# A change to a kernel

A Trainium2 kernel in Tile. Each change is traced through the code before it is run; then its result is given, and at the end why.

## The inputs

From the reference program:

~~~python
kernel_name = 'mk_conv_preact_d2_conv_nchw8_5b6c1f'
def setup_inputs(seed: int = 0):
    np.random.seed(seed)
    _w = jnp.asarray
    def _rec_inputs():
        import jax
        import jax.numpy as jnp
        _gk = jax.random.key(seed)
        x = 0.4999 + 0.2886 * jax.random.normal(jax.random.fold_in(_gk, 1), (32, 8, 256, 256), jnp.float32)
        return x
    x = _rec_inputs()
    def _L0_conv_setup():
        import jax, jax.numpy as jnp
        import numpy as np
        B, C_IN, C_OUT, HID, H, W = (32, 8, 8, 128, 256, 256)
        R, EPS, BETA, STEPS = (3.9, 0.3, 0.15, 15)
        GATE_HID = 8
        def _conv(x, w, b=None, groups=1):
            kh, kw = (w.shape[-2], w.shape[-1])
            y = jax.lax.conv_general_dilated(x, w, window_strides=(1, 1), padding=[(kh // 2, kh // 2), (kw // 2, kw // 2)], dimension_numbers=('NCHW', 'OIHW', 'NCHW'), feature_group_count=groups)
            if b is not None:
                y = y + b[None, :, None, None]
            return y
        key = jax.random.key(seed)
        ks = jax.random.split(key, 10)
        x = jax.random.uniform(ks[0], (B, C_IN, H, W), dtype=jnp.float32)
        K_raw = jnp.abs(jax.random.uniform(ks[1], (C_OUT, 1, 3, 3), dtype=jnp.float32))
        K_local = K_raw / K_raw.sum(axis=(-1, -2), keepdims=True)
        s = 0.05
        Wp = jax.random.normal(ks[2], (HID, C_IN, 3, 3), dtype=jnp.float32) * s
        bp = jax.random.normal(ks[3], (HID,), dtype=jnp.float32) * s
        Wu = jax.random.normal(ks[4], (C_OUT, HID, 1, 1), dtype=jnp.float32) * s
        bu = jax.random.normal(ks[5], (C_OUT,), dtype=jnp.float32) * s
        gate_in = C_IN + 2 * C_OUT
        Wg1 = jax.random.normal(ks[6], (GATE_HID, gate_in, 3, 3), dtype=jnp.float32) * s
        bg1 = jax.random.normal(ks[7], (GATE_HID,), dtype=jnp.float32) * s
        Wg2 = jax.random.normal(ks[8], (C_OUT, GATE_HID, 1, 1), dtype=jnp.float32) * s
        bg2 = jax.random.normal(ks[9], (C_OUT,), dtype=jnp.float32) * s
        return dict(x=x, K_local=K_local, Wp=Wp, bp=bp, Wu=Wu, bu=bu, Wg1=Wg1, bg1=bg1, Wg2=Wg2, bg2=bg2)
    _L0_conv_all = _L0_conv_setup()
    _L0_conv_in = {k: v for k, v in _L0_conv_all.items() if k in ('K_local', 'Wp', 'bp', 'Wu', 'bu', 'Wg1', 'bg1', 'Wg2', 'bg2', )}
    del _L0_conv_all
    def _L1_conv_setup():
        import jax
        import jax.numpy as jnp
        from jax import lax
        import numpy as np
        MAX_Q = 127.0
        def _quantize(v, scale):
            return jnp.clip(jnp.round(v * scale), -MAX_Q, MAX_Q)
        key = jax.random.key(seed)
        kx, kw, kb = jax.random.split(key, 3)
        x = jax.random.normal(kx, (32, 8, 384, 384), dtype=jnp.float32)
        weight = jax.random.normal(kw, (8, 8, 3, 3), dtype=jnp.float32) * 0.1
        bias = jax.random.normal(kb, (8,), dtype=jnp.float32) * 0.01
        return {'x': x, 'weight': weight, 'bias': bias}
    _L1_conv_all = _L1_conv_setup()
    _L1_conv_in = {k: v for k, v in _L1_conv_all.items() if k in ('weight', 'bias', )}
    del _L1_conv_all
    return {
        "x": x,
        "L0_conv_K_local": _L0_conv_in["K_local"],
        "L0_conv_Wp": _L0_conv_in["Wp"],
        "L0_conv_bp": _L0_conv_in["bp"],
        "L0_conv_Wu": _L0_conv_in["Wu"],
        "L0_conv_bu": _L0_conv_in["bu"],
        "L0_conv_Wg1": _L0_conv_in["Wg1"],
        "L0_conv_bg1": _L0_conv_in["bg1"],
        "L0_conv_Wg2": _L0_conv_in["Wg2"],
        "L0_conv_bg2": _L0_conv_in["bg2"],
        "L1_conv_weight": _L1_conv_in["weight"],
        "L1_conv_bias": _L1_conv_in["bias"],
    }
~~~

## The kernel

This version passes the check below. Parts that the changes do not touch are left out, as marked.

~~~python
from contextlib import ExitStack
import numpy as np
import concourse.bass as bass
import concourse.tile as tile
from concourse import mybir
from concourse._compat import with_exitstack
F32 = mybir.dt.float32
BF16 = mybir.dt.bfloat16
F32R = mybir.dt.float32r
AF = mybir.ActivationFunctionType
ALU = mybir.AluOpType
AX = mybir.AxisListType
DRAM = bass.MemoryType.DRAM
PSUM = bass.MemoryType.PSUM
P = 128
C = 8
H = W = 256
HID = 128
R_CML, EPS_CML, BETA, STEPS = 3.9, 0.3, 0.15, 15
GN_EPS = 1e-5
MAX_Q = 127.0
ROUND = 1.5 * 2.0**23
NB = 19
STEP = 14
PW = W + 2
PROWS = 268
ROW = 2 * C * PW
R4 = 32
NT = 9
TSTEP = 28
NJ = W // 4
GB = 4
NBUF = 3 * GB
FLOOR = -1.0e12
K_M, K_A, K_B, K_MASK, K_JUNK, K_GRP = 0, 384, 512, 640, 644, 646
K_COLS = 650
def _constants():
# ... lines 38 to 41 left out
    n = 2 * H * W
    same = (c[:, None] // 2) == (c[None, :] // 2)
    mask_a = (r >= 1) & (r <= 14)
    mask_b = (r >= 1) & (r <= 4)
    k[:, K_A : K_A + P] = same * mask_a[:, None] * (18.0 * W / n)
    k[:, K_B : K_B + P] = same * mask_b[:, None] * (1.0 * W / n)
    k[:, K_MASK + 0] = mask_a
    k[:, K_MASK + 1] = mask_b
# ... lines 50 to 54 left out
    for g in range(4):
        k[:, K_GRP + g] = c // 2 == g
    return k
def _patches(kl):
    q, r = np.arange(P) // R4, 2 * (np.arange(P) % 16) + np.arange(P) // 16 % 2
    dq, ky = q[:, None] - q[None, :], r[:, None] - r[None, :] + 1
    upper = (q >= 2)[:, None] & np.ones((P, P), bool)
    kxs = [dq + 2, dq, np.where(upper, dq - 2, dq + 4)]
    out, centre = np.zeros((P, kl.shape[0], 3, P), np.float32), np.zeros((P, 3, P), np.float32)
    for i, kx in enumerate(kxs):
        ok = (kx >= 0) & (kx <= 2) & (ky >= 0) & (ky <= 2)
        for c in range(kl.shape[0]):
            out[:, c, i, :] = np.where(ok, kl[c][ky.clip(0, 2), kx.clip(0, 2)], 0.0)
        centre[:, i, :] = (kx == 1) & (ky == 1)
    return out, centre
@with_exitstack
def kernel_body(
# ... lines 72 to 85 left out
):
    nc = tc.nc
    B = x.shape[0]
    V, S, G, T = nc.vector, nc.scalar, nc.gpsimd, nc.tensor
    def dram_ap(t, offset, dims):
        return bass.AP(t.tensor, t.offset + offset, dims)
    cp = ctx.enter_context(tc.tile_pool(name="const", bufs=1))
    dp = ctx.enter_context(tc.tile_pool(name="scratch", bufs=1, space=DRAM))
    masks = cp.tile([P, 4], F32, name="masks")
    sel_a = cp.tile([P, P], F32, name="sel_a")
    sel_b = cp.tile([P, P], F32, name="sel_b")
    avg = cp.tile([P, P], F32, name="avg")
    mhalf = cp.tile([P, 4], F32, name="mhalf")
    lw = cp.tile([P, C, 3, P], F32, name="lw")
    junk = cp.tile([P, 2], F32, name="junk")
    grp = cp.tile([P, 4], F32, name="grp")
    mean_x = cp.tile([P, B, 4], F32, name="mean_x")
    rstd_x = cp.tile([P, B, 4], F32, name="rstd_x")
    gw = cp.tile([P, 9, P], F32, name="gw")
    gw2 = cp.tile([P, P], F32, name="gw2")
    qw = cp.tile([P, 3, P], BF16, name="qw")
    wp_hi = cp.tile([P, 3, HID], F32R, name="wp_hi")
    wp_lo = cp.tile([P, 3, HID], F32R, name="wp_lo")
    wu_z = cp.tile([HID, 56], F32, name="wu_z")
    bp_sb = cp.tile([P, 1], F32, name="bp_sb")
    bv = cp.tile([P, 4], F32, name="bv")
    sw = cp.tile([P, 1], F32, name="sw")
    mean_y = cp.tile([P, B], F32, name="mean_y")
    rstd_y = cp.tile([P, B], F32, name="rstd_y")
    dev_y = cp.tile([P, B], F32, name="dev_y")
    zt = cp.tile([P, 64], F32, name="zt")
    xp_s = [dp.tile([PROWS, 2, C, PW], F32, name=f"xp_s{i}") for i in range(NBUF)]
    xq_s = [dp.tile([C, H, 4, NJ], F32, name=f"xq_s{i}") for i in range(NBUF)]
    cm_s = [dp.tile([PROWS, C, W], F32, name=f"cm_s{i}") for i in range(NBUF)]
    nc_s = [dp.tile([PROWS, C, W], F32, name=f"nc_s{i}") for i in range(NBUF)]
    y_s = [dp.tile([PROWS, C, W], F32, name=f"y_s{b}") for b in range(B)]
    with tc.tile_pool(name="prep", bufs=1) as pp, tc.tile_pool(name="prep2", bufs=2) as pp2:
        kt = pp.tile([P, K_COLS], F32, name="kt")
        nc.sync.dma_start(kt, konst)
        nc.sync.dma_start(lw, kloc)
        kc = pp.tile([P, 3, P], F32, name="kc")
        nc.sync.dma_start(kc, kcen)
        g1 = pp.tile([P, 216], F32, name="g1")
        nc.sync.dma_start(g1, wg1)
        g2 = pp.tile([P, C], F32, name="g2")
        nc.sync.dma_start(g2, wg2)
        wl = pp.tile([P, 72], F32, name="wl")
        nc.sync.dma_start(wl, w1)
        wp32 = pp.tile([P, 3, HID], F32, name="wp32")
# ... lines 135 to 146 left out
        ):
            k = 64 if w == W else 43
            for row, m in ((0, 1), (257, 5), (262, 5), (267, 1)):
                borders.append(
                    (
                        dram_ap(t, row * n * w, [[w, m * n], [k, w // k], [1, k]]),
                        zt[: m * n, :k].unsqueeze(1).to_broadcast([m * n, w // k, k]),
                    )
                )
        for _ in range(4 * GB):
            nc.scalar.dma_start(*borders.pop(0))
        V.tensor_copy(masks, kt[:, K_MASK : K_MASK + 4])
        V.tensor_copy(junk, kt[:, K_JUNK : K_JUNK + 2])
        V.tensor_copy(grp, kt[:, K_GRP : K_GRP + 4])
        V.tensor_copy(sel_a, kt[:, K_A : K_A + P])
# ... lines 162 to 164 left out
        lin = -R_CML * (1.0 - BETA)
        V.tensor_scalar(kc, kc, lin * (1.0 - EPS_CML), None, ALU.mult)
        for c in range(C):
            V.scalar_tensor_tensor(lw[:, c], lw[:, c], lin * EPS_CML, kc, ALU.mult, ALU.add)
        def blocks(dst, src, off):
            for dy in range(3):
                t = kt[:, K_M + dy * P : K_M + (dy + 1) * P].rearrange("p (r o) -> p r o", o=C)
                w = src[:, off(dy) : off(dy) + C].unsqueeze(1).to_broadcast([P, 16, C])
                if dy == 0:
                    V.tensor_tensor(dst.rearrange("p (r o) -> p r o", o=C), t, w, ALU.mult)
                else:
                    tmp = pp2.tile([P, P], F32, name="tmp", tag="tmp")
                    V.tensor_tensor(tmp.rearrange("p (r o) -> p r o", o=C), t, w, ALU.mult)
                    V.tensor_tensor(dst, dst, tmp, ALU.add)
        for s in range(3):
            for dx in range(3):
                blocks(gw[:, s * 3 + dx, :], g1, lambda dy: ((s * 3 + dy) * 3 + dx) * C)
        V.tensor_tensor(
            gw2.rearrange("p (r o) -> p r o", o=C),
            kt[:, K_M + P : K_M + 2 * P].rearrange("p (r o) -> p r o", o=C),
            g2.unsqueeze(1).to_broadcast([P, 16, C]),
            ALU.mult,
        )
        wmax = pp.tile([P, 1], F32, name="wmax")
        V.tensor_reduce(wmax, wl, AX.X, ALU.max, apply_absolute_value=True)
        wall = pp.tile([P, 1], F32, name="wall")
        G.partition_all_reduce(wall, wmax, P, bass.bass_isa.ReduceOp.max)
        V.reciprocal(sw, wall)
        V.tensor_scalar(sw, sw, MAX_Q, None, ALU.mult)
        V.tensor_scalar(wl, wl, sw, None, ALU.mult)
        V.tensor_scalar(wl, wl, ROUND, ROUND, ALU.add, ALU.subtract)
        V.tensor_scalar(wl, wl, MAX_Q, -MAX_Q, ALU.min, ALU.max)
        for dx in range(3):
            t32 = pp2.tile([P, P], F32, name="t32", tag="t32")
            blocks(t32, wl, lambda dy: (dy * 3 + dx) * C)
            V.tensor_copy(qw[:, dx, :], t32)
    with ExitStack() as one:
        one.enter_context(tc.manual_schedule(engines={mybir.EngineType.PE}))
        pool = lambda name, bufs, **kw: one.enter_context(
            tc.tile_pool(name=name, bufs=bufs, reuse_waits="tile", **kw)
        )
        hp, xp, sp2, gp, bp2 = pool("hp", 12), pool("xp", 4), pool("sp2", 1), pool("gp", 3), pool("bp2", 2)
        st, imp, wk, wk1, np_ = pool("st", 2), pool("imp", 3), pool("wk", 2), pool("wk1", 2), pool("np", 1)
        ps_c, ps_a = pool("ps_c", 6, space=PSUM), pool("ps_a", 2, space=PSUM)
        fixed = lambda shape, name, dt=F32: np_.tile(shape, dt, name=name)
        hi, lo = fixed([P, 2, 2, PW], "hi", F32R), fixed([P, 2, 2, PW], "lo", F32R)
# ... lines 211 to 219 left out
        TU = 2 * NT
        m_a = [fixed([P, TU, NJ + 2], f"m_a{i}") for i in range(2)]
        m_b = [fixed([P, TU, NJ + 1], f"m_b{i}") for i in range(2)]
        d_a = [fixed([P, TU, NJ], f"d_a{i}") for i in range(4)]
        d_b = [fixed([P, TU, NJ + 1], f"d_b{i}") for i in range(4)]
        for t in m_a:
            G.memset(t[:, :, 0], 0.0)
            G.memset(t[:, :, NJ + 1], 0.0)
        for t in d_b:
            G.memset(t[:, :, 0], 0.0)
            G.memset(t[:, :, NJ], 0.0)
        def normalise(jobs):
            def begin(b, gs):
                xrs = []
                for g in gs:
                    xr = xp.tile([P, 2, 2, W], F32, name="xr", tag="xr")
                    nc.sync.dma_start(
                        xr.rearrange("p c h w -> p (c h) w"),
                        dram_ap(x, (b * C + 2 * g) * H * W, [[W, P], [P * W, 4], [1, W]]),
                    )
                    xrs.append(xr)
                return b, gs, xrs
            def take(b, gs, xrs):
                mv = st.tile([P, 2, 2], F32, name="mv", tag="mv")
                stats = st.tile([P, 2, 2, 6], F32, name="stats", tag="stats")
                for i, xr in enumerate(xrs):
                    for j in range(2):
                        V.bn_stats(stats[:, i, j, :], xr[:, j].rearrange("p h w -> p (h w)"))
                    V.bn_aggr(mv[:, i, :], stats[:, i].rearrange("p j s -> p (j s)"))
                return b, gs, xrs, mv
            def scale(b, gs, xrs, mv):
                n = len(gs)
                m = mean_x[:, b, gs[0] : gs[0] + n]
                pm = ps_c.tile([P, 512], F32, name="pm", tag="pt")
                T.matmul(pm[:, 0:n], avg, mv[:, :n, 0], start=True, stop=True)
                V.tensor_copy(m, pm[:, 0:n])
                e = st.tile([P, 2], F32, name="e", tag="e")[:, :n]
                V.tensor_tensor(e, mv[:, :n, 0], m, ALU.subtract)
                V.tensor_tensor(e, e, e, ALU.mult)
                V.tensor_tensor(e, e, mv[:, :n, 1], ALU.add)
                return e
            def stores(b, g, xq):
                for h in range(2):
# ... lines 263 to 266 left out
                for h in range(2):
                    for j, src in enumerate((hi, lo)):
                        nc.sync.dma_start(
                            dram_ap(
# ... lines 271 to 273 left out
                            ),
                            src.bitcast(F32)[:, :, h, :],
                        )
                ready.add((b, g))
            def end(b, gs, xrs, e):
                n = len(gs)
                pv = ps_c.tile([P, 512], F32, name="pv", tag="pt")
                T.matmul(pv[:, 0:n], avg, e, start=True, stop=True)
                rstd = rstd_x[:, b, gs[0] : gs[0] + n]
                V.tensor_scalar(rstd, pv[:, 0:n], GN_EPS, None, ALU.add)
                G.tensor_tensor(rstd, rstd, mhalf[:, 0:n], ALU.pow)
                for g, xr in zip(gs, xrs):
                    flat = xr.rearrange("p c h w -> p (c h w)")
                    V.tensor_scalar(
                        flat, flat, mean_x[:, b, g : g + 1], rstd_x[:, b, g : g + 1],
                        ALU.subtract, ALU.mult,
                    )
                    xq = sp2.tile([P, 2, 2, 4, NJ], F32, name="xq", tag="xq")
                    S.activation(
                        xq.rearrange("p c h q j -> p (c h) q j"),
                        xr.rearrange("p c h (j q) -> p (c h) q j", q=4),
                        AF.Copy,
                    )
                    inner = lambda t: t[:, :, :, 1 : 1 + W]
                    V.tensor_copy(inner(hi), xr)
                    G.tensor_tensor(inner(lo), xr, inner(hi).bitcast(F32), ALU.subtract)
                    yield 0.5
                    stores(b, g, xq)
                    yield 0.5
            ahead = None
            for job in [*jobs, None]:
                now = begin(*job) if job else None
                yield 0.5
                if ahead:
                    e = scale(*ahead)
                    yield 1.0
                    yield from end(*ahead[:3], e)
                ahead = take(*now) if job else None
                yield 0.5
        NG = B // GB
        ready = set()
        def lattice(g):
            def load(u):
                c, out, dmas = u % C, [], []
                assert all((u // C * GB + i, c // 2) in ready for i in range(GB))
                for s in range(2):
                    i = (2 * u + s) % 4
                    da, db = d_a[i], d_b[i]
                    for k in range(2):
                        src = xq_s[((u // C) * GB + 2 * s + k) % NBUF]
                        ts = slice(NT * k, NT * k + NT)
                        for i in range(8):
                            q, odd = divmod(i, 2)
                            dims = [[2 * W, 16], [TSTEP * W, NT], [1, NJ]]
                            dmas.append(
                                (
                                    da[16 * i : 16 * i + 16, ts, :],
                                    dram_ap(src, (c * H + odd) * W + q * NJ, dims),
                                )
                            )
                    dmas.append((db[R4:, :, 0:NJ], da[: P - R4, :, :]))
                    dmas.append((db[:R4, :, 1 : 1 + NJ], da[P - R4 :, :, :]))
                    out.append((da, db))
                return out, dmas
            def begin(ds, ts):
                (da, _), (_, db) = ds
                V.scalar_tensor_tensor(
                    m_a[0][:, ts, 1 : 1 + NJ], da[:, ts, :], 1.0, da[:, ts, :], ALU.subtract, ALU.mult
                )
                V.scalar_tensor_tensor(m_b[1][:, ts, :], db[:, ts, :], 1.0, db[:, ts, :], ALU.subtract, ALU.mult)
                for t in (*ds[0], *ds[1]):
                    S.activation(t[:, ts, :], t[:, ts, :], AF.Copy, scale=BETA)
            def store(b, c, fmt, t, k):
                dmas = []
                for q in range(4):
                    o = 1 if fmt == "b" and q == 0 else 0
                    phase = (q if fmt == "a" else (q + 3) % 4) * NJ
                    for odd in range(2):
                        part = R4 * q + 16 * odd
                        dst = dram_ap(
                            cm_s[b % NBUF],
                            ((3 + odd) * C + c) * W + phase,
                            [[2 * C * W, 14], [TSTEP * C * W, NT], [1, NJ]],
                        )
                        dmas.append((dst, t[part + 1 : part + 15, NT * k : NT * k + NT, o : o + NJ]))
                qs = ((0, 4, 0, 0),) if fmt == "a" else ((0, 1, 3, 1), (1, 4, 0, 0))
                for i, row, tile_ in ((0, 0, 0), (15, H - 2, NT - 1)):
                    for q0, q1, phase, o in qs:
                        dst = dram_ap(
                            cm_s[b % NBUF],
                            ((1 + row) * C + c) * W + phase * NJ,
                            [[NJ, q1 - q0], [C * W, 2], [1, NJ]],
                        )
                        dmas.append(
                            (dst, t[R4 * q0 + i : R4 * q1 : 16, NT * k + tile_, o : o + NJ])
                        )
                return dmas
            def background(n):
                for _ in range(min(n, len(later))):
                    nc.sync.dma_start(*later.pop(0))
                    n -= 1
                    issued[0] += 1
                if g == 0 and units.keys() - {0}:
                    for _ in range(min(n, len(borders))):
                        nc.sync.dma_start(*borders.pop(0))
            def exchange(t, k):
                above, below = slice(NT * k, NT * k + NT - 1), slice(NT * k + 1, NT * k + NT)
                nc.sync.dma_start(t[0::16, below, :], t[14::16, above, :])
                nc.sync.dma_start(t[15::16, above, :], t[1::16, below, :])
            tiles = [slice(6 * i, 6 * i + 6) for i in range(3)]
            if g == 0:
                units[0], dmas = load(0)
                for d in dmas:
                    nc.sync.dma_start(*d)
                for ts in tiles:
                    begin(units[0], ts)
            for c in range(C):
                u = g * C + c
                ds = units[u]
                for step in range(STEPS):
                    if step == 7 and u + 1 < NG * C:
                        units[u + 1], dmas = load(u + 1)
                        later.extend(dmas)
                    if step == STEPS - 1:
                        background(len(later))
                    for i, ts in enumerate(tiles):
                        jobs = []
                        for s in range(2):
                            a2b = (step + s) % 2 == 0
                            n = NJ + 1 if a2b else NJ
                            pt = ps_c.tile([P, 512], F32, name="pt", tag="pt")
                            jobs.append((s, a2b, n, pt[:, : 6 * n].rearrange("p (t j) -> p t j", j=n)))
                        for part in range(3):
                            for s, a2b, n, pt in jobs:
                                own = m_a[s][:, ts, 1 : 2 + NJ] if a2b else m_b[s][:, ts, 0:NJ]
                                beside = m_a[s][:, ts, 0 : 1 + NJ] if a2b else m_b[s][:, ts, 1 : 1 + NJ]
                                low = a2b == (part != 1)
                                half = slice(0, 64) if low else slice(64, P)
                                k = 2 if part == 2 else 0 if a2b else 1
                                T.matmul(
                                    pt[half], lw[:, c, k, half], beside if part == 2 else own,
                                    start=part < 2, stop=part > 0,
                                )
                        for s, a2b, n, pt in jobs:
                            gt = gp.tile([P, 6 * (NJ + 1)], F32, name="gt", tag="gt")
                            gt = gt[:, : 6 * n].rearrange("p (t j) -> p t j", j=n)
                            d = ds[s][1 if a2b else 0]
                            V.scalar_tensor_tensor(gt, pt, FLOOR, d[:, ts, :], ALU.max, ALU.add)
                            if step == STEPS - 1:
                                V.tensor_scalar(d[:, ts, :], gt, 0.0001, 1.0 - 0.0001, ALU.max, ALU.min)
                                continue
                            to = m_b[s][:, ts, :] if a2b else m_a[s][:, ts, 1 : 1 + NJ]
                            V.scalar_tensor_tensor(to, gt, 1.0, gt, ALU.subtract, ALU.mult)
                            if a2b:
                                edge = m_b[s][:, ts, 0 : NJ + 1 : NJ]
                                G.tensor_tensor(
                                    edge, edge, junk.unsqueeze(1).to_broadcast([P, 6, 2]), ALU.mult
                                )
                        for s, a2b, n, pt in jobs:
                            for k in range(2):
                                if i != k + 1:
                                    continue
                                if step == STEPS - 1:
                                    b = g * GB + 2 * s + k
                                    later.extend(store(b, c, "b" if a2b else "a", ds[s][1 if a2b else 0], k))
                                elif not a2b:
                                    exchange(m_a[s], k)
                        if step == STEPS - 1 and u + 1 in units:
                            begin(units[u + 1], ts)
                        background(3)
                    yield 5.91
            stored[g] = issued[0] + len(later)
            if g == NG - 1:
                background(len(later))
        ROWS = ((2, 4, 10, 12, 3, 5, 11, 13), (1, 6, 8, 14, 7, 9))
        FIRST, LAST = (2, 4, 10, 12), (1, 7, 9, 14)
        RUNS = (
            (((2, 4, 0),), ((10, 4, 0),)),
            (((6, 2, 0), (1, 1, 2)), ((8, 2, 0), (14, 1, 2))),
        )
        def rows(b, p, part):
            im = imp.tile([P, 2, 4, PW], F32R, name="im", tag="im")
            if p == 9:
                for q in range(2):
                    nc.sync.dma_start(
                        im.bitcast(F32)[64 * q : 64 * q + 48, 0, :2, :],
                        dram_ap(xp_s[b % NBUF], (252 + 2 * q) * ROW, [[PW, 48], [ROW, 2], [1, PW]]),
                    )
                return im
            for q, runs in enumerate(RUNS[part]):
                for first, n, at in runs:
                    for k in range(2):
                        nc.sync.dma_start(
                            im.bitcast(F32)[64 * q : 64 * q + 48, k, at : at + n, :],
                            dram_ap(
                                xp_s[b % NBUF],
                                (28 * p + STEP * k + first - 1) * ROW,
                                [[PW, 48], [ROW, n], [1, PW]],
                            ),
                        )
            return im
        loaded = {}
        def nca(b):
            def hidden(pair):
                phs = [ps_c.tile([P, 512], F32, name="ph", tag="pt") for _ in pair]
                n = pair[0].shape[1] * W
                for dx in range(3):
                    for w in (wp_hi, wp_lo):
                        for i, (ph, rhs) in enumerate(zip(phs, pair)):
                            T.matmul(
                                ph[:, :n].rearrange("p (h w) -> p h w", w=W),
                                w[64 * i : 64 * i + 48, dx, :],
                                rhs[:, :, dx : dx + W],
                                start=(dx == 0 and w is wp_hi),
                                stop=(dx == 2 and w is wp_lo),
                            )
                hs = []
                for ph in phs:
                    h = hp.tile([P, 512], F32, name="h", tag="h")
                    S.activation(h[:, :n], ph[:, :n], AF.Relu, bias=bp_sb)
                    hs.append(h)
                return hs
            def place(acc, rr, h, cols, first, last):
                g, i = rr // 4, rr % 4
                T.matmul(
                    acc[32 * g : 32 * g + 32, :cols], wu_z[:, 24 - 8 * i : 56 - 8 * i], h,
                    start=first, stop=last,
                )
            def products(acc, part, hs):
                for rr in ROWS[part]:
                    place(acc, rr, hs[rr], 512, rr in FIRST, rr in LAST)
            pend = done = None
            def drain():
                acc, p, part, hs = pend
                products(acc, part, hs)
                if part == 1:
                    o = wk.tile([P, 2, W], F32, name="nca", tag="nca", bufs=3)
                    S.activation(
                        o, acc.rearrange("p (k w) -> p k w", w=W), AF.Sigmoid, bias=bv[:, 2:3]
                    )
                    return (
                        dram_ap(
                            nc_s[b % NBUF],
# ... lines 517 to 522 left out
            for p in range(9):
                for part in range(2):
                    im = ahead
                    ahead = rows(b, p + part, 1 - part)
                    hs = {}
                    for i in range(4 - part):
                        two = hidden([im[64 * q : 64 * q + 48, :, i, :] for q in range(2)])
                        for q, runs in enumerate(RUNS[part]):
                            first, n, at = runs[0] if i < runs[0][1] else runs[1]
                            hs[first + i - at] = two[q]
                        if i == 1 and pend:
                            if done:
# ... lines 535 to 537 left out
                            yield 4.8
                        elif i == 1 or i == 3 - part:
                            yield 1.4 * (i % 2 + 1)
                    if part == 0:
                        acc = ps_a.tile([P, 512], F32, name="acc", tag="acc")
                    pend = (acc, p, part, hs)
            im = ahead
            if all((b + 1, g) in ready for g in range(4)):
# ... lines 546 to 552 left out
            acc = ps_a.tile([P, 512], F32, name="acc", tag="acc")
# ... lines 554 to 556 left out
            o = wk.tile([P, 2, W], F32, name="nca", tag="nca", bufs=3)
# ... lines 558 to 560 left out
        def scales(b):
            sc = st.tile([P, 4], F32, name="sc", tag="sc")
            pick = st.tile([P, 4], F32, name="pick", tag="pick")
            for i, t in enumerate((mean_x, rstd_x)):
                V.tensor_tensor(pick, t[:, b, :], grp, ALU.mult)
                V.tensor_reduce(sc[:, i : i + 1], pick, AX.X, ALU.add)
            for i in range(2):
                V.tensor_tensor(sc[:, 2 + i : 3 + i], sc[:, 0:1], masks[:, 2 + i : 3 + i], ALU.mult)
            return sc
        def stage(b, p, sc):
            k0, n = 2 * p, (2 if p < 9 else 1)
            xnb, cmb, nb = xnbs[p % 2], cmbs[(10 * b + p) % 3], nbs[(10 * b + p) % 3]
            nc.sync.dma_start(
# ... lines 574 to 576 left out
            cq = bp2.tile([P, 2, W], F32, name="cq", tag="cq")
# ... lines 578 to 581 left out
            xb = bp2.tile([P, 2, W], F32, name="xb", tag="xb", bufs=3)
            if p in (0, 9):
                G.memset(xb, 0.0)
            for k in range(n):
                r0, r1_ = (1 if k0 + k == 0 else 0), (16 if k0 + k < NB - 1 else 5)
                nc.sync.dma_start(
                    xb[r0 * C : r1_ * C, k, :],
# ... lines 589 to 593 left out
                )
            return xnb, xb, cmb, nb, cq, k0, n, sc
        def arrange(xnb, xb, cmb, nb, cq, k0, n, sc):
            for k in range(n):
# ... lines 598 to 601 left out
            for k in range(n):
                i = 2 if k0 + k == 0 else 3 if k0 + k == NB - 1 else 0
                V.tensor_scalar(
                    xnb[:, k, 1 : 1 + W], xb[:, k, :], sc[:, i : i + 1], sc[:, 1:2],
                    ALU.subtract, ALU.mult,
                )
            d = wk1.tile([P, 2, W], F32, name="d", tag="d")
            nin = nb[:, :n, 1 : 1 + W]
            G.tensor_tensor(d[:, :n, :], cmb[:, :n, 1 : 1 + W], nin, ALU.subtract)
            G.tensor_tensor(xb[:, :n, :], xb[:, :n, :], nin, ALU.add)
            return xnb, cmb, nb, d, xb
        staged = {}
        def begin_gate(b):
            sc = scales(b)
            return sc, stage(b, 0, sc)
        def gate(b):
            st_a = st.tile([P, 9, 6], F32, name="st_a", tag="st_a")
            st_b = st.tile([P, 6], F32, name="st_b", tag="st_b")
            mx = st.tile([P, 10], F32, name="mx", tag="mx")
            mn = st.tile([P, 10], F32, name="mn", tag="mn")
            def finish(p, r1, d, f):
                k0, n = 2 * p, (2 if p < 9 else 1)
                cols = n * W
                three = lambda t: t[:, :cols].rearrange("p (k w) -> p k w", w=W)
                pg = ps_c.tile([P, 512], F32, name="pg", tag="pt")
                for half in (slice(0, 64), slice(64, P)):
                    T.matmul(pg[half, :cols], gw2[:, half], r1[:, :cols], start=True, stop=True)
                gt = wk.tile([P, 512], F32, name="gate", tag="gate", bufs=3)
                S.activation(gt[:, :cols], pg[:, :cols], AF.Sigmoid, bias=bv[:, 1:2])
                y = gt
                V.tensor_tensor(three(y), three(gt), d[:, :n, :], ALU.mult)
                V.tensor_tensor(three(y), three(y), f[:, :n, :], ALU.add)
                rows = STEP if p < 9 else 4
                to_store = (
                    dram_ap(
# ... lines 637 to 639 left out
                )
                V.bn_stats(st_a[:, p, :] if p < 9 else st_b, y[:, :cols])
                V.tensor_reduce(mx[:, p : p + 1], y[:, :cols], AX.X, ALU.max)
                V.tensor_reduce(mn[:, p : p + 1], y[:, :cols], AX.X, ALU.min)
                return to_store
            last = done = None
            if b not in staged:
                staged[b] = begin_gate(b)
                yield 2.0
                staged[b] = staged[b][0], arrange(*staged[b][1])
            sc, ahead = staged.pop(b)
            for p in range(10):
                n = 2 if p < 9 else 1
                xnb, cmb, nb, d, f = ahead
                pa = ps_a.tile([P, 512], F32, name="pa", tag="acc")
                three = pa[:, : n * W].rearrange("p (k w) -> p k w", w=W)
                i = 0
                for s, t in ((0, xnb), (1, cmb), (2, nb)):
                    if s == 2 and p < 9:
                        ahead = arrange(*ahead)
                    elif s == 2 and b + 1 in staged:
                        staged[b + 1] = staged[b + 1][0], arrange(*staged[b + 1][1])
                    for dx in range(3):
                        for half in (slice(0, 64), slice(64, P)):
                            T.matmul(
                                three[half], gw[:, s * 3 + dx, half], t[:, :n, dx : dx + W],
                                start=(i == 0), stop=(i == 8),
                            )
# ... lines 668 to 672 left out
                    if s == 0 and p < 9:
                        ahead = stage(b, p + 1, sc)
                    elif s == 0 and (b + 1) % GB:
                        staged[b + 1] = begin_gate(b + 1)
                    if s == 1 and sums:
                        sums.pop(0)()
                    if s == 2:
                        r1 = wk.tile([P, 512], F32, name="r1", tag="r1")
                        S.activation(r1[:, : n * W], pa[:, : n * W], AF.Relu, bias=bv[:, 0:1])
                        last = (p, r1, d, f)
                    yield 3.5 if s == 0 and p else 2.6
            if done:
                nc.sync.dma_start(*done)
# ... lines 686 to 688 left out
            ma = st.tile([P, 2], F32, name="ma", tag="ma")
            mb = st.tile([P, 2], F32, name="mb", tag="mb")
            e = st.tile([P, 2], F32, name="e2", tag="e2")
            m, rstd = mean_y[:, b : b + 1], rstd_y[:, b : b + 1]
            def total(a, c):
                pm = ps_c.tile([P, 512], F32, name="pm", tag="pt")
                T.matmul(pm[:, 0:1], sel_a, a, start=True, stop=False)
                T.matmul(pm[:, 0:1], sel_b, c, start=False, stop=True)
                return pm[:, 0:1]
            def gather():
                V.bn_aggr(ma, st_a.rearrange("p k s -> p (k s)"))
                V.bn_aggr(mb, st_b)
            def means():
                V.tensor_copy(m, total(ma[:, 0:1], mb[:, 0:1]))
                for i, t in enumerate((ma, mb)):
                    V.tensor_tensor(e[:, i : i + 1], t[:, 0:1], m, ALU.subtract)
                    V.tensor_tensor(e[:, i : i + 1], e[:, i : i + 1], e[:, i : i + 1], ALU.mult)
                    V.tensor_tensor(e[:, i : i + 1], e[:, i : i + 1], t[:, 1:2], ALU.add)
            def deviations():
                V.tensor_scalar(rstd, total(e[:, 0:1], e[:, 1:2]), GN_EPS, None, ALU.add)
                G.tensor_tensor(rstd, rstd, mhalf[:, 0:1], ALU.pow)
                d = st.tile([P, 6], F32, name="dv", tag="dv")
# ... lines 711 to 715 left out
                for i in range(2):
                    lo_, hi_ = d[:, 2 * i + 1 : 2 * i + 2], d[:, 2 * i : 2 * i + 1]
                    V.tensor_scalar(lo_, lo_, -1.0, None, ALU.mult)
                    V.tensor_tensor(d[:, 4 + i : 5 + i], hi_, lo_, ALU.max)
                    V.tensor_tensor(
                        d[:, 4 + i : 5 + i], d[:, 4 + i : 5 + i], masks[:, i : i + 1], ALU.mult
                    )
                V.tensor_tensor(d[:, 4:5], d[:, 4:5], d[:, 5:6], ALU.max)
                V.tensor_tensor(dev_y[:, b : b + 1], d[:, 4:5], rstd, ALU.mult)
            sums.extend((gather, means, deviations))
        def chain(*gens):
            for gen in gens:
                yield from gen
        def together(main, t_main, filler, t_filler):
            done_m = done_f = 0.0
            for w in main:
                done_m += w
                while filler and done_f * t_main < done_m * t_filler:
                    try:
                        done_f += next(filler)
                    except StopIteration:
                        filler = None
            if filler:
                for _ in filler:
                    pass
        def both(a, t_a, b, t_b):
            done_a = done_b = 0.0
            while a or b:
                if b is None or a and done_a * t_b <= done_b * t_a:
                    w = next(a, None)
                    if w is None:
                        a = None
                        continue
                    done_a += w
                else:
                    w = next(b, None)
                    if w is None:
                        b = None
                        continue
                    done_b += w
                yield w
        def prep(g, groups=((0, 1), (2, 3))):
            return normalise([(b, gs) for gs in groups for b in range(g * GB, g * GB + GB)])
        def images(f, g):
            for b in range(g * GB, g * GB + GB):
                yield from f(b)
        units, later, issued, stored, sums = {}, [], [0], {}, []
        def after(g, gen):
            while issued[0] < stored[g]:
                yield 4.0
            yield from gen
        T_NCA, T_GATE, T_PREP, T_LATTICE = 520.0, 340.0, 34.0, 8 * 45 * 1.97
# ... lines 768 to 784 left out
    with ExitStack() as two:
        two.enter_context(tc.manual_schedule())
        pool = lambda name, bufs, **kw: two.enter_context(
            tc.tile_pool(name=name, bufs=bufs, reuse_waits="tile", **kw)
# ... lines 789 to 791 left out
        def load(b):
            y = yp.tile([P, NB, W], F32, name="yb", tag="yb")
            (nc.sync if b < 4 else nc.scalar).dma_start(
                y, dram_ap(y_s[b], 0, [[W, P], [STEP * C * W, NB], [1, W]])
            )
            return y
        ys = {b: load(b) for b in range(4)}
        gmax = sp.tile([P, 1], F32, name="gmax")
        V.tensor_reduce(gmax, dev_y, AX.X, ALU.max)
        gall = sp.tile([P, 1], F32, name="gall")
        G.partition_all_reduce(gall, gmax, P, bass.bass_isa.ReduceOp.max)
        sx = sp.tile([P, 1], F32, name="sx")
        V.reciprocal(sx, gall)
        V.tensor_scalar(sx, sx, MAX_Q, None, ALU.mult)
        inv = sp.tile([P, 1], F32, name="inv")
        V.tensor_tensor(inv, sx, sw, ALU.mult)
        V.reciprocal(inv, inv)
        qs = sp.tile([P, B], F32, name="qs")
        V.tensor_scalar(qs, rstd_y, sx, None, ALU.mult)
        qwm = sp.tile([P, 2, 3, P], BF16, name="qwm")
        for i in range(2):
            V.tensor_scalar(qwm[:, i], qw, masks[:, 2 + i : 3 + i], None, ALU.mult)
        qt = [[qp.tile([P, n, PW], BF16, name=f"qt{i}{j}") for j, n in enumerate((10, 9))] for i in range(2)]
# ... lines 815 to 817 left out
        HALVES = ((0, 10), (10, NB))
        def scaled(b, y, h):
            h0, h1 = HALVES[h]
            t = tp.tile([P, 10, W], F32, name="tq", tag="tq")[:, : h1 - h0, :]
            V.tensor_scalar(
                t, y[:, h0:h1, :], mean_y[:, b : b + 1], qs[:, b : b + 1], ALU.subtract, ALU.mult
            )
            V.tensor_scalar(t, t, ROUND, ROUND - MAX_Q, ALU.add, ALU.max)
            return t
        def quantised(b, t, h):
            for k0, k1 in ((0, 10),) if h == 0 else ((0, 8), (8, 9)):
                V.tensor_scalar(
                    qt[b % 2][h][:, k0:k1, 1 : 1 + W], t[:, k0:k1, :], ROUND + MAX_Q, ROUND,
                    ALU.min, ALU.subtract,
                )
        def convolved(b, h):
            h0, h1 = HALVES[h]
            o = op.tile([P, 10, W], F32, name="ob", tag="ob")
            for k0 in range(0, h1 - h0, 2):
                n = min(2, h1 - h0 - k0)
                pt = ps.tile([P, 512], F32, name="pt2", tag="pt2")
# ... lines 839 to 853 left out
        def store(queue, b, o, h, ks):
            for k in ks:
                rows = STEP if k < NB - 1 else 4
                queue.dma_start(
                    dram_ap(out, b * C * H * W + STEP * k * W, [[W, rows], [H * W, C], [1, W]]),
                    o[C : C + rows * C, k - HALVES[h][0], :],
                )
# ... lines 861 to 886 left out
):
# ... lines 888 to 890 left out
    rep = lambda v: np.tile(v, (16, 1))
# ... lines 892 to 899 left out
    ins = {
        "x": a(x),
        "konst": _constants(),
        "kloc": kloc,
        "kcen": kcen,
        "wp": wp,
# ... lines 906 to 912 left out
    ins = {k: np.ascontiguousarray(v) for k, v in ins.items()}
    nc = bacc.Bacc("TRN2", target_bir_lowering=False, num_devices=1)
    aps = [
        nc.dram_tensor(f"in_{k}_dram", v.shape, mybir.dt.from_np(v.dtype), kind="ExternalInput").ap()
        for k, v in ins.items()
    ]
    aps.append(nc.dram_tensor("out_0_dram", a(x).shape, F32, kind="ExternalOutput").ap())
# ... lines 920 to 924 left out
~~~

## The check

Each version is built for the chip and then run in the instruction-level simulator with its race detector on. The run must end, and the outputs must be finite and agree with the reference within bounds. A version can fail by a data race, a semaphore race, a deadlock, NaN or inf, wrong values, a read of memory that it has not written, or a refusal by the build. The simulator fills memory that was never written with NaN and refuses most reads of bytes that still belong to an earlier tile. Tile gives a tile its slot at its first write; tiles of one tag take their slots in the order in which the code first writes them, while other ready work may be reordered; a deadlock over slots is found when the kernel is built.

## Change 1, to the kernel above

~~~diff
--- before.py
+++ after.py
@@ -381,6 +381,7 @@
                 nc.sync.dma_start(t[0::16, below, :], t[14::16, above, :])
                 nc.sync.dma_start(t[15::16, above, :], t[1::16, below, :])
             tiles = [slice(6 * i, 6 * i + 6) for i in range(3)]
+            after_it = mybir.DependencyInfo(mybir.DependencyClass.Sync, mybir.DependencyReason.DATA)
             if g == 0:
                 units[0], dmas = load(0)
                 for d in dmas:
@@ -396,24 +397,45 @@
                         later.extend(dmas)
                     if step == STEPS - 1:
                         background(len(later))
+                    def job(i, s):
+                        a2b = (step + s) % 2 == 0
+                        n = NJ + 1 if a2b else NJ
+                        pt = ps_c.tile([P, 512], F32, name="pt", tag="pt")
+                        return s, a2b, n, pt[:, : 6 * n].rearrange("p (t j) -> p t j", j=n)
+                    def blocks_of(i, one, diagonal, first):
+                        s, a2b, n, pt = one
+                        ts = tiles[i]
+                        own = m_a[s][:, ts, 1 : 2 + NJ] if a2b else m_b[s][:, ts, 0:NJ]
+                        beside = m_a[s][:, ts, 0 : 1 + NJ] if a2b else m_b[s][:, ts, 1 : 1 + NJ]
+                        k = 0 if a2b else 1
+                        low, high = slice(0, 64), slice(64, P)
+                        if diagonal:
+                            parts = ((low, low, k, own), (high, high, k, own))
+                        elif a2b:
+                            parts = ((low, high, k, own), (high, low, 2, beside))
+                        else:
+                            parts = ((high, low, k, own), (low, high, 2, beside))
+                        for src, dst, w, rhs in parts:
+                            mm = T.matmul(
+                                pt[dst], lw[src, c, w, dst], rhs[src], start=first, stop=not first
+                            )
+                            key = i, s, dst.start
+                            if first:
+                                begun[key] = mm.ins.name
+                            else:
+                                tc.add_manual_dep(mm.ins, begun[key], after_it, reason="same bank")
+                    work, begun = [], {}
+                    def turn(i, first):
+                        if first:
+                            work.append([job(i, s) for s in range(2)])
+                        x0, x1 = work[i]
+                        for s, one in ((0, x0), (1, x1)):
+                            blocks_of(i, one, (s == 0) == first, first)
+                    TURNS = (((0, True), (1, True), (0, False)), ((2, True), (1, False)), ((2, False),))
                     for i, ts in enumerate(tiles):
-                        jobs = []
-                        for s in range(2):
-                            a2b = (step + s) % 2 == 0
-                            n = NJ + 1 if a2b else NJ
-                            pt = ps_c.tile([P, 512], F32, name="pt", tag="pt")
-                            jobs.append((s, a2b, n, pt[:, : 6 * n].rearrange("p (t j) -> p t j", j=n)))
-                        for part in range(3):
-                            for s, a2b, n, pt in jobs:
-                                own = m_a[s][:, ts, 1 : 2 + NJ] if a2b else m_b[s][:, ts, 0:NJ]
-                                beside = m_a[s][:, ts, 0 : 1 + NJ] if a2b else m_b[s][:, ts, 1 : 1 + NJ]
-                                low = a2b == (part != 1)
-                                half = slice(0, 64) if low else slice(64, P)
-                                k = 2 if part == 2 else 0 if a2b else 1
-                                T.matmul(
-                                    pt[half], lw[:, c, k, half], beside if part == 2 else own,
-                                    start=part < 2, stop=part > 0,
-                                )
+                        for t in TURNS[i]:
+                            turn(*t)
+                        jobs = work[i]
                         for s, a2b, n, pt in jobs:
                             gt = gp.tile([P, 6 * (NJ + 1)], F32, name="gt", tag="gt")
                             gt = gt[:, : 6 * n].rearrange("p (t j) -> p t j", j=n)
~~~

### Trace

**Step 1. The diff.**
- Hunk 1 adds `after_it`, a Sync/DATA dependency record.
- Hunk 2 replaces the three K=128 matmuls per (tile, s) by four K=64 matmuls (`blocks_of`). They write `pt` (tag "pt", pool `ps_c`, 6 banks) and read `lw`, `m_a` and `m_b`.
- `begun` and `add_manual_dep` tie each second matmul to the first one on the same output half.
- `TURNS` reorders PE work. The V, G, exchange and `begin` work of tile `i` still follows, with `jobs = work[i]`.

**Step 2. Do the four blocks give the old sum?** `_patches` has `dq = q_src - q_dst`, with low meaning q 0,1 and high meaning q 2,3.
- k=0 uses `dq + 2`. Low to low gives kx 1, 2, 3, so part is live. High to high is the same. Low to high (dq -1..-3) gives 1, 0, -1, live. High to low gives 3..5, all zero.
- k=2 uses `dq - 2` for high sources. High to low gives -1..1, live, and high to high gives -3..-1, zero. For low sources it uses `dq + 4`: low to high gives 3..1, live, and low to low gives 3..5, zero.
- k=1 uses `dq`. High to low gives 1..3, live, and low to high is negative, zero.

The old a2b code computed k=0 own on both halves plus k=2 beside on the low half. Its live blocks are LL, HH, LH (own, k=0) and HL (beside, k=2). The new a2b branch has `((low, high, k, own), (high, low, 2, beside))`, a match. Old b2a was k=1 own on both plus k=2 beside on the high half. Its live blocks are LL, HH, HL (own) and LH (beside), and the new else branch names those. Only zero products are dropped.

**Step 3. Operand shapes.** `lw[src, c, w, dst]` is [64, 64] and `rhs[src]` is [64, 6, 64 or 65]. Both start at partition 0 or 64, and the output starts at 0 or 64. Columns are at most 6*65 = 390 fp32 = 1560 bytes, inside one 2 KiB bank. All inputs are F32 in SBUF. These are array positions (0 or 64, 0 or 64), which the Trainium skill's tensor engine page allows at multiples of 32.

**Step 4. Accumulation bits.** For i=0, s=0: LL with start=True clears quadrants 0-1, and HH with start=True clears quadrants 2-3. LH then has start=False onto high, and HL has start=False onto low. For s=1, `(s == 0) == first` is False on the first turn. LH and HL therefore start, and LL and HH accumulate. Each half gets exactly one start, then one stop. The Trainium skill's PSUM page puts the clear at bank × written quadrants, so one half's start leaves the other half's bits alone.

**Step 5. Can row tiles collide in a bank?** The second LH (rows 0-63, output high) follows HH (rows 64-127, output high) in the same quadrants. Queue order alone is not enough across row tiles. The key is `(i, s, 64)`, `begun[key]` holds HH, and `tc.add_manual_dep(mm.ins, begun[key], after_it, ...)` makes a Sync edge. HL is likewise tied to LL by key `(i, s, 0)`. For s=1, LL waits on HL and HH on LH. Both dst values occur once per turn, so no key is overwritten before use. The last trip (2, False) looks up the (2, True) keys, which exist.

**Step 6. What of the first pair, LL beside HH?** They may overlap, come from different row tiles and share a bank, with no edge between them. Their outputs are partitions 0-63 and 64-127, hence disjoint quadrants. The PSUM page of the Trainium skill quotes a vendor sentence forbidding different row tiles in one bank. It reports the measured row-tile error for one bank × quadrant, and gives that as the guard unit. By that unit the pair is clean. The vendor sentence leaves a residue of risk here.

**Step 7. Slots.** One step opens s0,s1 for tile 0, then for tile 1 (4 banks), then after tile 0's V reads for tile 2 (6 in all). The only `yield 5.91` lies after all three tiles, so no other generator takes a "pt" slot in between. A seventh allocation needs a free slot, and the V reads that free these six stand earlier in the code and need only earlier PE work. PE order is F0 F1 S0, F2 S1, S2, and V for tile 0 needs only S0. No cycle forms, and every dependency points backwards.

**Step 8. Is a source read after it is overwritten, or before it is written?** F1 and F2 now run ahead of V for tiles 0 and 1.
- In a mid step, s with a2b reads `m_a[s]` and V writes `m_b[s]`; with b2a it is reversed. Each s keeps its own buffers.
- `exchange(m_a[s], k)` runs only for `not a2b`, while that s's matmuls read `m_b[s]`.
- At step 14, s=0 reads `m_a[0]` and s=1 reads `m_b[1]`, exactly what `begin(units[u + 1], ts)` overwrites. S0 precedes `begin(ts0)`, and S1 precedes `begin(ts1)`. S2 precedes `begin(ts2)`. The `begin` for tile 0 writes slices 0-5, and pending F/S1/S2 reads slices 6-17.
- The next step's F0 and F1 stand after all V writes and both exchanges in code order, so they get tracked waits.

**Step 9. V's read of `pt`.** It needs all four matmuls, and the last one's completion must imply the others. The tensor engine page says matmuls complete in program order even across tiles, so waiting on the last covers LH as well. Reuse of a bank waits for that V read, so an old tile's row-tile writers have ended.

**Step 10. Names.** `step` and `c` in the closures are used at once in the same trip. `k` and `ts` inside `blocks_of` are local. `work, begun = [], {}` is set before the first `turn`. `turn(1, True)` appends index 1 before `work[1]` is read. The outer `ts` still serves V. Rounding changes only by the grouping of fp32 sums; after 15 steps the difference likely stays small.

**Step 11. Weighing.** No printed line yields a fault. The riskiest new accesses are row-tile writes into one bank: same-half pairs are closed by the `add_manual_dep` edge, and the opposite halves of each first pair by disjoint quadrants. The forecast is a pass; a bank conflict seen per whole bank is the main alternative.

Verdict before the run: it passes the check (chance of passing: 77 in 100).

### Result

The version failed with a data race.

~~~text
PsumBankConflict: PSUM bank conflict (core 0): PE WRITE(pt_585) and the earlier PE WRITE(pt_585) both use PSUM bank 1, partitions 64-95, and nothing orders them: the earlier instruction is PE instruction #10 and engine PE is only synchronized with PE instructions through #8. PSUM collision: two Tensor Engine matmuls from different row tiles (stationary operands at SBUF partitions 64 and 0, tiling mode 64x64) write the same PSUM bank quadrant (partitions 64-127 and 64-127) without ordering. The PE array runs different row tiles of one tiling mode concurrently; on trn2 this is NRT error 1004 (PSUM_COLLISION) at 4 or more fp32 columns per matmul and silently wrong sums at 1-2 columns.
Prior Instruction I-588 :  PE Matmult out=[dt.float32@pt_585_set+32768:[[512, 64], [1, 390]]] in=[dt.float32@m_a0_391_set+76033:[[1188, 64], [66, 6], [1, 65]], dt.float32@lw_65_set+196672:[[3072, 64], [1, 64]]] start_tensor_calc=True stop_tensor_calc=False tile_size=(64, 64) tile_position=(64, 64) 
Current Instruction I-597 :  PE Matmult out=[dt.float32@pt_585_set+32768:[[512, 64], [1, 390]]] in=[dt.float32@m_a0_391_set+1:[[1188, 64], [66, 6], [1, 65]], dt.float32@lw_65_set+64:[[3072, 64], [1, 64]]] start_tensor_calc=False stop_tensor_calc=True tile_size=(64, 64) tile_position=(0, 64) 
~~~

## Trying a fix

I-588 reads `m_a0` at 76033 = 64*1188 + 1 and sits at tile_position (64, 64): it is the starting high-to-high block of tile 0, s=0. I-597 reads `m_a0` at 1, sits at (0, 64), and is the accumulating low-to-high block. Both write partitions 64-127 of `pt_585`. I-588 is PE instruction #10, while PE is synchronised only through #8. The `tc.add_manual_dep(...)` edge evidently produced no wait on PE's own completion; queue order remained, which is insufficient across row tiles. The split into `lw[src, c, w, dst]` with `rhs[src]` brought the fault in. Every second turn has it. A repair that keeps the split and the shared bank must supply completion order. A one-column read by another engine between the turns does so, and needs no extra PSUM bank or full-size addition.

~~~diff
--- before.py
+++ after.py
@@ -223,4 +223,5 @@
         d_a = [fixed([P, TU, NJ], f"d_a{i}") for i in range(4)]
         d_b = [fixed([P, TU, NJ + 1], f"d_b{i}") for i in range(4)]
+        peek = fixed([P, 2], "peek")
         for t in m_a:
             G.memset(t[:, :, 0], 0.0)
@@ -382,5 +383,4 @@
                 nc.sync.dma_start(t[15::16, above, :], t[1::16, below, :])
             tiles = [slice(6 * i, 6 * i + 6) for i in range(3)]
-            after_it = mybir.DependencyInfo(mybir.DependencyClass.Sync, mybir.DependencyReason.DATA)
             if g == 0:
                 units[0], dmas = load(0)
@@ -417,13 +417,8 @@
                             parts = ((high, low, k, own), (low, high, 2, beside))
                         for src, dst, w, rhs in parts:
-                            mm = T.matmul(
+                            T.matmul(
                                 pt[dst], lw[src, c, w, dst], rhs[src], start=first, stop=not first
                             )
-                            key = i, s, dst.start
-                            if first:
-                                begun[key] = mm.ins.name
-                            else:
-                                tc.add_manual_dep(mm.ins, begun[key], after_it, reason="same bank")
-                    work, begun = [], {}
+                    work = []
                     def turn(i, first):
                         if first:
@@ -432,4 +427,7 @@
                         for s, one in ((0, x0), (1, x1)):
                             blocks_of(i, one, (s == 0) == first, first)
+                        if first:
+                            for s, _, _, pt in work[i]:
+                                S.activation(peek[:, s : s + 1], pt[:, 0, 0:1], AF.Copy)
                     TURNS = (((0, True), (1, True), (0, False)), ((2, True), (1, False)), ((2, False),))
                     for i, ts in enumerate(tiles):
~~~

The ScalarE copy reads column 0 on all 128 partitions, so it waits for both starting blocks. Each accumulating block overwrites that column and must wait for the copy, which puts a semaphore chain between the row tiles. Six banks still suffice, and all edges point backwards. The new risks are a read of an open accumulation group, which the chip allows but the simulator may refuse, and two more floats per partition in a pool whose space is partly unprinted. Chance of passing: 77 in 100.

The patched version stopped with an error in the simulator.

~~~text
RuntimeError: Attempt to read from psum tensor pt_586 but that data is in the middle of an accumulation group. 
~~~

### A second try, on top of the first

The first try's cause is not refuted, but its patch fell short: the copy it added cannot be made. The message names a read of `pt_586` in the middle of an accumulation group. `blocks_of` issues the starting blocks with `stop=not first`, hence False, and the added `S.activation(peek[:, s : s + 1], pt[:, 0, 0:1], AF.Copy)` reads the bank before the accumulating blocks close it. The order can instead be supplied outside PSUM. All four blocks of one (tile, s) read column 1 of `m_a[s]` or `m_b[s]`: it lies in both `own` and `beside`, on all partitions between them. Copying one such element per partition onto itself between the turns must wait for the starting blocks' reads, and the accumulating blocks must wait for that write.

~~~diff
--- before.py
+++ after.py
@@ -223,5 +223,4 @@
         d_a = [fixed([P, TU, NJ], f"d_a{i}") for i in range(4)]
         d_b = [fixed([P, TU, NJ + 1], f"d_b{i}") for i in range(4)]
-        peek = fixed([P, 2], "peek")
         for t in m_a:
             G.memset(t[:, :, 0], 0.0)
@@ -428,6 +427,7 @@
                             blocks_of(i, one, (s == 0) == first, first)
                         if first:
-                            for s, _, _, pt in work[i]:
-                                S.activation(peek[:, s : s + 1], pt[:, 0, 0:1], AF.Copy)
+                            for s, a2b, _, _ in work[i]:
+                                fence = (m_a if a2b else m_b)[s][:, 6 * i, 1:2]
+                                S.activation(fence, fence, AF.Copy)
                     TURNS = (((0, True), (1, True), (0, False)), ((2, True), (1, False)), ((2, False),))
                     for i, ts in enumerate(tiles):
~~~

Each copy waits for the later starting block of its pair, so both have completed; each accumulating block reads the rewritten element and waits for the copy. No open group is read and no tile is added. A copy keeps the fp32 value, and column 1 is neither a zero pad nor a `junk` edge. In-place ScalarE copies already occur in `begin`. What remains is whether Tile's waits reach PE as expected, and any fault still hidden, such as a later bank conflict. Chance of passing: 82 in 100.

The patched version passed the check.

The run shows that the fence's chain from PE to ScalarE and back satisfies the race detector, so the cure holds in the simulator; the patched version was not run on a chip. All four quarter blocks and `TURNS` survive. Given up is PE's independence in the accumulating turns: each now waits for copies that share ScalarE with the other generators' activations. The removal of `add_manual_dep` was not tested alone. `hidden` also uses two row tiles, but gives each its own `ph`.

## Why change 1 failed

The rule stands in the message and in the Trainium skill's PSUM page: different row tiles must not write one bank × quadrant at the same time. Before the change, `lw[:, c, k, half]` made every lattice matmul use all 128 rows, so no two of them came from separate row tiles.

The first try met a second rule, the simulator's: a PSUM group is not to be read before the matmul that stops it.

Chip harm is unclear. Both sources report error 1004 for actual overlap at such widths. In the failing version six matmuls stand between the pair, among them another at (64, 64), and the tensor engine page measured in-order starts. Spacing may avoid overlap, but no semaphore guarantees it.

The trace in hindsight. Step 5 reached the exact pair and then closed it wrongly: "makes a Sync edge". It checked that each key existed and took the recorded edge for a semaphore wait. Tile leaves two TensorE accesses to one PSUM bank in queue order, and nothing printed shows that the added record turns this into a wait. That left the wait unproved, and the step itself had said that queue order is not enough.

Step 11 rested the pass on that edge and named the wrong alternative, a conflict seen per whole bank. Step 6 holds so far as the runs show: the message works by quadrant, and the patched version still issues LL beside HH. Step 9's in-order completion serves the reader; it does not hold back the start of a later writer. Steps 2 and 3 hold.

To carry over. When different row tiles of one tiling mode write the same quadrant of one PSUM bank, as after a matmul is split by source partitions, look for a wait on the first one's completion before the second, by a semaphore or through another engine's tracked access, or for an explicit drain; a recorded dependency between the two matmuls does not by itself show one.
